# A change to a kernel

A Trainium2 kernel in raw Bass. Each change is traced through the code before it is run; then its result is given, and at the end why.

## The inputs

From the reference program:

~~~python
kernel_name = 'mk_cond_resid_d4_seqx_r4_5d671f'
~~~

The reference program's inputs, by name, type and shape:

~~~text
x: float32 [128, 64, 1024]
cond_128: float32 [128, 128]
fside_S_0: float32 [64]
L0_cond_weight: float32 [64, 16, 9]
L0_cond_c_weight: float32 [64, 128]
L1_cond_W0: float32 [128, 128]
L1_cond_b0: float32 [128]
L1_cond_W1: float32 [128, 128]
L1_cond_b1: float32 [128]
L1_cond_W2: float32 [128, 8]
L1_cond_b2: float32 [8]
L1_cond_weight: float32 [8, 64, 64, 1]
L1_cond_bias_k: float32 [8, 64]
L2_cond_W0: float32 [128, 128]
L2_cond_b0: float32 [128]
L2_cond_W1: float32 [128, 128]
L2_cond_b1: float32 [128]
L2_cond_W2: float32 [128, 8]
L2_cond_b2: float32 [8]
L2_cond_weight: float32 [8, 64, 64, 1]
L2_cond_bias_k: float32 [8, 64]
L3_cond_W0: float32 [128, 128]
L3_cond_b0: float32 [128]
L3_cond_W1: float32 [128, 128]
L3_cond_b1: float32 [128]
L3_cond_W2: float32 [128, 8]
L3_cond_b2: float32 [8]
L3_cond_weight: float32 [8, 64, 64, 1]
L3_cond_bias_k: float32 [8, 64]
~~~

## The kernel

This version passes the check below. Parts that the changes do not touch are left out, as marked.

~~~python
from contextlib import ExitStack
import numpy as np
import concourse.bass as bass
from concourse import mybir
F32 = mybir.dt.float32
F32R = mybir.dt.float32r
ALU = mybir.AluOpType
ACT = mybir.ActivationFunctionType
AX_X = mybir.AxisListType.X
B, C, L = 128, 64, 1024
G, CG = 4, 16
TAPS, PAD = 9, 4
PH = 8
J = L // PH
QP = PH // 2
JX = J + 1
S = 4
NQ = B // S
PR = S // 2
D = 128
K = 8
KR = K + 1
PARTS = 4
NL = 3
N = S * J
NH = C // 2
NG = 4
TG = NH // NG
NTAB = NL * TG
BIAS_TURNS = (5, 13)
BIAS_PRODUCTS = (7, 15)
CONV_AFTER = {3: (1, 0), 6: (1, 1), 9: (1, 2), 12: (1, 3), 16: (2, 0), 20: (2, 1)}
CH = 12
CW = NL * NH * 2 * C // CH
NET = dict(cond=B, w0=NL * D, b01=2 * NL, cw=C, fcol=1, w1=NL * D, w2=NL * K)
KEPT = dict(ident=128, parity=2)
ROW = dict(frow=C, b2=NL * K)
TOEP = dict(toep=2 * G * 128, eye_tap=2 * 128)
def columns(tile, widths):
    out, at = {}, 0
    for name, n in widths.items():
        out[name] = tile[:, at:at + n]
        at += n
    return out
def cond_resid_kernel(nc, x_h, net_h, kept_h, row_h, toep_h, mixrow_h, mats_h, out_h):
    with ExitStack() as ctx:
        def sb(name, shape, dt=F32):
            return ctx.enter_context(nc.sbuf_tensor(name, shape, dt))
        def sem(name):
            return ctx.enter_context(nc.semaphore(name))
        bank = [ctx.enter_context(nc.psum_tensor(f"bank{i}", [128, 512], F32)) for i in range(8)]
        conv_ps, mix_ps = bank[0:4], bank[4:6]
        pair_ps, comp_ps = bank[6], bank[7]
        table = [sb(f"table{n}", [128, B // 2, C]) for n in range(NL)]
        early = columns(table[2][:].rearrange("p b c -> p (b c)"), dict(net=sum(NET.values()), mixrow=NL * K * C))
        net = early["net"]
        mixrow = early["mixrow"][0:C + 1].rearrange("p (n m) -> p n m", n=NL)
        kept = sb("kept", [128, sum(KEPT.values())])
        row = sb("row", [1, sum(ROW.values())])
        part = columns(net, NET)
        cond, cw = part["cond"], part["cw"]
        ident, parity = columns(kept, KEPT).values()
        w0, w1, w2 = (part[n].rearrange("p (n m) -> p n m", n=NL) for n in ("w0", "w1", "w2"))
        b01 = part["b01"].rearrange("p (t n) -> p t n", t=2)
        fcol = part["fcol"][0:C, :]
        frow, b2 = columns(row, ROW).values()
        toep_hi = sb("toep_hi", [128, 2, G, 128], F32R)
        toep_lo = sb("toep_lo", [128, 2, G, 128], F32R)
        mixtab = sb("mixtab", [128, NL, NH, 2 * C], F32R)
        ones = sb("ones", [1, B])
        top = sb("top", [B, NL])
        expo = sb("expo", [B, NL, K])
        total = sb("total", [B, NL])
        recip = sb("recip", [B, NL])
        att = sb("att", [B, NL, K])
# ... lines 76 to 78 left out
        vrow = sb("vrow", [B, C])
        vcol = sb("vcol", [C + 1, B])
# ... lines 81 to 86 left out
        out_sb = sb("out_sb", [128, 2, S, QP * J])
        y_sb, y_hi, y_lo = (mixtab[:, n].rearrange("p (r h s) j -> p r h s j", r=2, h=QP) for n in range(NL))
        y_sb = y_sb.bitcast(F32)
        mats = x_sb[:, 1].rearrange("p g s j -> p (g s j)")[0:KR * CH, 0:CW]
        mats_hi = conv_sb[:, 1].rearrange("p g n -> p (g n)")[0:KR * CH, 0:CW].bitcast(F32R)
        mats_lo = out_sb[:, 0].rearrange("p s n -> p (s n)")[0:KR * CH, 0:CW].bitcast(F32R)
        second = columns(out_sb[:, 1].rearrange("p s n -> p (s n)"), dict(TOEP, hid1=NL * B, hid2=NL * B))
        toep, eye_tap = second["toep"], second["eye_tap"]
        toep_all = out_sb[:, 1].rearrange("p s n -> p (s n)")[:, 0:sum(TOEP.values())]
        hid1, hid2 = (second[n].rearrange("p (n b) -> p n b", n=NL) for n in ("hid1", "hid2"))
        a1_pair = sb("a1_pair", [128, 2, PR, C])
# ... lines 98 to 100 left out
        mix_f = sb("mix_f", [128, S * G, 2, CG])
        mix_hi = sb("mix_hi", [128, 2, S, 128], F32R)
        mix_lo = sb("mix_lo", [128, 2, S, 128], F32R)
        net_in, kept_in, toep_in, mats_in, mixrow_in, tab_in = (
            sem(n) for n in ("net_in", "kept_in", "toep_in", "mats_in", "mixrow_in", "tab_in"))
        mats_hi_set, mats_lo_set, parts_zero, parts_set = (
            sem(n) for n in ("mats_hi_set", "mats_lo_set", "parts_zero", "parts_set"))
        mixtab_zero = sem("mixtab_zero")
        x_in = [sem("x_in0"), sem("x_in1")]
        stored = [sem("stored0"), sem("stored1")]
        ones_set, toep_set, zeros_set = sem("ones_set"), sem("toep_set"), sem("zeros_set")
        hid1_ps, hid1_set, hid2_ps, hid2_set = sem("hid1_ps"), sem("hid1_set"), sem("hid2_ps"), sem("hid2_set")
        c0_ps, c0_set = sem("c0_ps"), sem("c0_set")
        logit_ps, centred, exp_set, att_set = sem("logit_ps"), sem("centred"), sem("exp_set"), sem("att_set")
        softmax_chain, bias_chain = sem("softmax_chain"), sem("bias_chain")
# ... lines 116 to 118 left out
        toep_hi_set, toep_lo_set = sem("toep_hi_set"), sem("toep_lo_set")
# ... lines 120 to 123 left out
        mixf_set, mixhi_set, mixlo_set = sem("mixf_set"), sem("mixhi_set"), sem("mixlo_set")
        mix_done, out_act, out_dve = sem("mix_done"), sem("out_act"), sem("out_dve")
        def shared(t):
            return t % 4 != 3
        def dve_banks(t):
            return sum(shared(u) for u in range(t))
        PEEL = 4
        def wait(eng, s, value):
            if not isinstance(value, int) or value > 0:
                eng.wait_ge(s, value)
        block = ctx.enter_context(nc.Block())
        @block.sync
        def _(sp):
            def load(q, par):
                sp.dma_start(x_sb[:, par].rearrange("p g s j -> p (g s j)"),
                             x_h[bass.ds(q * 128, 128), :]).then_inc(x_in[par], 16)
            def store(q, par):
                sp.wait_ge(out_act, 2 * q + 2)
                sp.wait_ge(out_dve, 2 * q + 2)
                sp.dma_start(out_h[bass.ds(q * 128, 128), :],
                             out_sb[:, par].rearrange("p s n -> p (s n)")).then_inc(stored[par], 16)
            def move(q, par, g):
                if g == 0:
                    wait(sp, ylo_set, q - 1)
                sp.wait_ge(conv_out, 4 * q + g + 1)
                sp.dma_start(y_sb[32 * g:32 * g + 32, par].rearrange("p h s j -> p h (s j)"),
                             conv_sb[:, par, g, :]).then_inc(moved[par], 16)
            sp.dma_start(net, net_h).then_inc(net_in, 16)
            sp.dma_start(kept[:], kept_h).then_inc(kept_in, 16)
            sp.dma_start(row[:], row_h).then_inc(net_in, 16)
            sp.dma_start(toep_all, toep_h).then_inc(toep_in, 16)
            sp.dma_start(mats, mats_h).then_inc(mats_in, 16)
            load(0, 0)
            sp.dma_start(mixrow, mixrow_h).then_inc(mixrow_in, 16)
            sp.wait_ge(mixtab_zero, 2)
            for i, (src, ready) in enumerate(((mats_hi, mats_hi_set), (mats_lo, mats_lo_set))):
                sp.wait_ge(ready, 1)
                for j in range(2):
                    rows = slice(KR * (2 * i + j), KR * (2 * i + j + 1))
                    dst = mixtab[rows].rearrange("k n c m -> k (n c m)").rearrange("k (c n) -> k c n", c=CH)
                    sp.dma_start(dst.bitcast(F32), src.bitcast(F32)).then_inc(tab_in, 16)
            load(1, 1)
            sp.wait_ge(xhi_set, 1)
            sp.wait_ge(xlo_set, 1)
            load(2, 0)
            sp.wait_ge(tab_ps, TG)
            for g in range(G):
                move(0, 0, g)
            def step(q, par):
                if not isinstance(q, int) or q + 2 < NQ:
                    sp.wait_ge(xhi_set, q + 1)
                    sp.wait_ge(xlo_set, q + 1)
                    load(q + 2, par)
                move(q, par, 0)
                if not isinstance(q, int) or q >= 3:
                    store(q - 3, 1 - par)
                for g in range(1, G):
                    move(q, par, g)
            for q in range(1, PEEL):
                step(q, q % 2)
            with sp.Fori(PEEL // 2, NQ // 2 - 1) as it:
                step(2 * it, 0)
                step(2 * it + 1, 1)
            step(NQ - 2, 0)
            step(NQ - 1, 1)
            for q in range(NQ - 3, NQ):
                store(q, q % 2)
            for par in range(2):
                sp.wait_ge(stored[par], 16 * (NQ // 2))
        @block.gpsimd
        def _(pool):
            nc.gpsimd.memset(mixtab[:, 1:].bitcast(F32), 0.0).then_inc(mixtab_zero, 1)
            nc.gpsimd.memset(ones[:], 1.0).then_inc(ones_set, 1)
            nc.gpsimd.memset(vcol[:], 1.0).then_inc(ones_set, 1)
            nc.gpsimd.memset(att_pad[:].bitcast(F32), 0.0).then_inc(parts_zero, 1)
            pool.wait_ge(parts_zero, 1)
            nc.gpsimd.memset(att_parts[:, :, 0::2, K:KR].bitcast(F32), 1.0).then_inc(parts_zero, 1)
            nc.gpsimd.memset(a2_diag[:], 0.0).then_inc(zeros_set, 1)
            nc.gpsimd.memset(a3_diag[:], 0.0).then_inc(zeros_set, 1)
            pool.wait_ge(zeros_set, 2)
            def lower_mats(q, par):
                wait(pool, a21_ps, q - 1)
                wait(pool, a3_in, 2 * q if not isinstance(q, int) or q > 1 else 0)
                here = bass.ds(PR * q, PR)
                wait(pool, pair_in, 3 * q)
                nc.gpsimd.tensor_copy(a1_pair[:, par], table[0][:, here, :]).then_inc(pair_in, 1)
                for h in range(2):
                    rows = slice(C * h, C * h + C)
                    pool.wait_ge(pair_in, 3 * q + h + 1)
                    nc.gpsimd.tensor_copy(a2_diag[rows, par, :, C * h:C * h + C],
                                          table[1][rows, here, :]).then_inc(pair_in, 1)
            def upper_mats(q, par):
                wait(pool, comp_done, q - 1)
                pool.wait_ge(pair_in, 3 * q + 3)
                here = bass.ds(PR * q, PR)
                for h in range(2):
                    rows = slice(C * h, C * h + C)
                    wait(pool, a3_in, 2 * q + h)
                    nc.gpsimd.tensor_copy(a3_diag[rows, par, :, C * h:C * h + C],
                                          table[2][rows, here, :]).then_inc(a3_in, 1)
            def tables_full(t):
                pool.wait_ge(tab_act, t)
                pool.wait_ge(tab_dve, dve_banks(t))
            tables_full(2 * TG)
            lower_mats(0, 0)
            lower_mats(1, 1)
            pool.wait_ge(pair_in, 6)
            tables_full(NTAB)
            upper_mats(0, 0)
            upper_mats(1, 1)
            def step(q, par):
                lower_mats(q, par)
                upper_mats(q, par)
            for q in range(2, PEEL):
                step(q, q % 2)
            with pool.Fori(PEEL // 2, NQ // 2) as it:
                step(2 * it, 0)
                step(2 * it + 1, 1)
        @block.tensor
        def _(pe):
            mm = nc.tensor.matmul
            def conv(q, par, g):
                if g == 0:
                    pe.wait_ge(xhi_set, q + 1)
                    pe.wait_ge(xlo_set, q + 1)
                wait(pe, conv_out, 4 * q + g - 3)
                o = conv_ps[g][:, :].rearrange("p (s j) -> p s j", s=S)
                for i, (w, v) in enumerate(((toep_hi, x_hi), (toep_lo, x_hi), (toep_hi, x_lo))):
                    for d in range(2):
                        last = mm(o, w[:, d, g, :], v[:, par, g, :, d:d + J], start=i + d == 0, stop=i + d == 3)
                last.then_inc(conv_done, 1)
            def compose_lower(q, par):
                pe.wait_ge(pair_in, 3 * q + 3)
                wait(pe, a21_set, 2 * q)
                for pr in range(PR):
                    last = mm(pair_ps[:, C * pr:C * pr + C], a2_diag[:, par, pr, :], a1_pair[:, par, pr, :],
                              start=True, stop=True)
                last.then_inc(a21_ps, 1)
            def compose_upper(q, par):
                pe.wait_ge(a21_set, 2 * q + 2)
                pe.wait_ge(a3_in, 2 * q + 2)
                wait(pe, mixf_set, 2 * q)
                for pr in range(PR):
                    last = mm(comp_ps[:, 128 * pr:128 * pr + 128],
                              a21_dup[:, par, pr].rearrange("p g r i -> p (g r i)"), a3_diag[:, par, pr, :],
                              start=True, stop=True)
                last.then_inc(comp_done, 1)
            def mix(q, par, s):
                if s == 0:
                    pe.wait_ge(yhi_set, q + 1)
                    pe.wait_ge(ylo_set, q + 1)
                    pe.wait_ge(mixlo_set, q + 1)
                wait(pe, out_dve if s % 2 else out_act, 2 * q + s // 2)
                m_hi, m_lo = mix_hi[:, par, s, :], mix_lo[:, par, s, :]
                v_hi, v_lo = y_hi[:, par, :, s, :], y_lo[:, par, :, s, :]
                o = mix_ps[s % 2][:, :].rearrange("p (h j) -> p h j", h=QP)
                mm(o, m_hi, v_hi, start=True, stop=False)
                mm(o, m_lo, v_hi, start=False, stop=False)
                mm(o, m_hi, v_lo, start=False, stop=True).then_inc(mix_done, 1)
            pe.wait_ge(net_in, 32)
            pe.wait_ge(ones_set, 2)
            for n in range(NL):
                last = mm(bank[4][:, B * n:B * n + B], w0[:, n, :], cond, start=True, stop=True)
            last.then_inc(hid1_ps, 1)
            mm(bank[5][:, 0:C], cond, cw, start=True, stop=False)
            mm(bank[5][:, 0:C], ones[:], frow, start=False, stop=True).then_inc(c0_ps, 1)
            mm(bank[6][0:C, 0:B], cw, cond, start=True, stop=True).then_inc(c0_ps, 1)
            pe.wait_ge(hid1_set, NL)
            for n in range(NL):
                last = mm(bank[7][:, B * n:B * n + B], w1[:, n, :], hid1[:, n, :], start=True, stop=True)
            last.then_inc(hid2_ps, 1)
            pe.wait_ge(hid2_set, NL)
            for n in range(NL):
                o = bank[4][:, K * n:K * n + K]
                mm(o, hid2[:, n, :], w2[:, n, :], start=True, stop=False)
                last = mm(o, ones[:], b2[:, K * n:K * n + K], start=False, stop=True)
            last.then_inc(logit_ps, 1)
            pe.wait_ge(toep_hi_set, 1)
            pe.wait_ge(toep_lo_set, 1)
            conv(0, 0, 0)
            conv(0, 0, 1)
            def bias_products(n):
                if n == 0:
                    pe.wait_ge(mixrow_in, 16)
                    pe.wait_ge(c0_set, 2)
                else:
                    pe.wait_ge(vcol_set, n)
                mm(bank[5][:, :], vcol[:], mixrow[:, n, :], start=True, stop=True).then_inc(prod_ps, 1)
            def bias_turn(n):
                pe.wait_ge(vrow_set, n + 1)
                nc.tensor.transpose(bank[5][0:C, 0:B], vrow[:], ident).then_inc(vcol_ps, 1)
            bias_products(0)
            pe.wait_ge(parts_set, 2)
            pe.wait_ge(kept_in, 16)
            for n in range(NL):
                last = nc.tensor.transpose(bank[7][:, B * n:B * n + B], att_pad[:, n, :].bitcast(F32), ident)
            last.then_inc(att_t_ps, 1)
            conv(0, 0, 2)
            conv(0, 0, 3)
            pe.wait_ge(att_t_set, 1)
            pe.wait_ge(tab_in, 16 * PARTS)
            t_bank = [bank[4], bank[6], bank[7]]
            for t in range(NTAB):
# ... lines 327 to 330 left out
                for i in range(NG):
                    last = mm(t_bank[t % 3][:, B * i:B * i + B], mixtab[:, n, NG * c + i, :], att_t[:, n, :],
                              start=True, stop=True)
                last.then_inc(tab_ps, 1)
                if t in CONV_AFTER:
                    q, g = CONV_AFTER[t]
# ... lines 337 to 346 left out
            nc.tensor.transpose(bank[5][:, 0:B], vdup[:].rearrange("b g r o -> b (g r o)"),
                                ident).then_inc(vcol_ps, 1)
            conv(2, 0, 2)
            conv(2, 0, 3)
            pe.wait_ge(tab_act, NTAB)
            pe.wait_ge(tab_dve, dve_banks(NTAB))
            compose_lower(0, 0)
            compose_upper(0, 0)
            compose_lower(1, 1)
            mix(0, 0, 0)
            pe.wait_ge(vcol_set, NL)
            mix(0, 0, 1)
            compose_upper(1, 1)
            mix(0, 0, 2)
            mix(0, 0, 3)
            def step(q, par):
                for g in range(G):
                    conv(q, par, g)
                    if g == 0:
                        compose_lower(q - 1, 1 - par)
                    mix(q - 2, par, g)
                    if g == 1:
                        compose_upper(q - 1, 1 - par)
            step(3, 1)
            with pe.Fori(PEEL // 2, NQ // 2) as it:
                step(2 * it, 0)
                step(2 * it + 1, 1)
# ... lines 374 to 382 left out
        def _(act):
            def x_high(q, it, par):
                act.wait_ge(x_in[par], 16 * it + 16)
                wait(act, conv_done, 4 * q - 4)
                nc.scalar.activation(x_hi[:, par].rearrange("p g s j -> p (g s j)"),
                                     x_sb[:, par].rearrange("p g s j -> p (g s j)"), ACT.Copy).then_inc(xhi_set, 1)
            def conv_copy(q, it, par, g):
                act.wait_ge(conv_done, 4 * q + g + 1)
                if g == 0:
                    wait(act, moved[par], 16 * G * it)
                nc.scalar.activation(conv_sb[:, par, g, :], conv_ps[g][:, :], ACT.Copy).then_inc(conv_out, 1)
            def a21_copy(q, par):
                act.wait_ge(a21_ps, q + 1)
                wait(act, comp_done, q - 1)
                for pr in range(PR):
                    src = pair_ps[:, C * pr:C * pr + C].rearrange("p (g o i) -> p g o i", g=G, o=1)
                    nc.scalar.activation(a21_dup[:, par, pr], src.to_broadcast([128, G, 2, CG]),
                                         ACT.Copy).then_inc(a21_set, 1)
            def mix_high(q, par):
                act.wait_ge(mixf_set, 2 * q + 2)
                nc.scalar.activation(mix_hi[:, par].rearrange("p s n -> p (s n)"),
                                     mix_f[:].rearrange("p a r o -> p (a r o)"), ACT.Copy).then_inc(mixhi_set, 1)
            def finish(q, it, par, s):
                act.wait_ge(mix_done, 4 * q + s + 1)
                if s == 0:
                    wait(act, stored[par], 16 * it)
                nc.scalar.activation(out_sb[:, par, s, :], mix_ps[s % 2][:, :], ACT.Identity,
                                     bias=beta[:, bass.ds(S * q + s, 1)]).then_inc(out_act, 1)
            act.wait_ge(hid1_ps, 1)
            for n in range(NL):
                nc.scalar.activation(hid1[:, n, :], bank[4][:, B * n:B * n + B], ACT.Gelu,
                                     bias=b01[:, 0, n:n + 1]).then_inc(hid1_set, 1)
            act.wait_ge(toep_set, 1)
            nc.scalar.activation(toep_hi[:].rearrange("p d g m -> p (d g m)"), toep,
                                 ACT.Copy).then_inc(toep_hi_set, 1)
            act.wait_ge(hid2_ps, 1)
            for n in range(NL):
                nc.scalar.activation(hid2[:, n, :], bank[7][:, B * n:B * n + B], ACT.Gelu,
                                     bias=b01[:, 1, n:n + 1]).then_inc(hid2_set, 1)
            act.wait_ge(mats_in, 16)
            nc.scalar.activation(mats_hi, mats, ACT.Copy).then_inc(mats_hi_set, 1)
            x_high(0, 0, 0)
            act.wait_ge(centred, 1)
            nc.scalar.activation(expo[:], expo[:], ACT.Exp).then_inc(exp_set, 1)
            conv_copy(0, 0, 0, 0)
            conv_copy(0, 0, 0, 1)
            act.wait_ge(att_t_ps, 1)
            nc.scalar.activation(att_t[:], bank[7][:, 0:NL * B].rearrange("k (n b) -> k n b", n=NL),
                                 ACT.Copy).then_inc(att_t_set, 1)
            conv_copy(0, 0, 0, 2)
            conv_copy(0, 0, 0, 3)
            x_high(1, 0, 1)
            def table_bank(t):
                n, c = divmod(t, TG)
                act.wait_ge(tab_ps, t + 1)
                for half in range(1 if shared(t) else 2):
                    src = t_bank[t % 3][C * half:C * half + C, :].rearrange("m (i p h) -> m p i h", i=NG, h=2)
                    at = NH * half + NG * c
                    for h in range(2):
                        last = nc.scalar.activation(table[n][C * h:C * h + C, :, at:at + NG],
                                                    src[:, :, :, h], ACT.Copy)
                last.then_inc(tab_act, 1)
            t_bank = [bank[4], bank[6], bank[7]]
            for t in range(NTAB):
                table_bank(t)
                if t - 1 in CONV_AFTER:
                    q, g = CONV_AFTER[t - 1]
                    conv_copy(q, q // 2, q % 2, g)
                if t == TG:
                    x_high(2, 1, 0)
                if t - 1 in BIAS_TURNS:
                    act.wait_ge(vcol_ps, BIAS_TURNS.index(t - 1) + 1)
                    nc.scalar.activation(vcol[0:C, :], bank[5][0:C, 0:B], ACT.Copy).then_inc(vcol_set, 1)
            a21_copy(0, 0)
            conv_copy(2, 1, 0, 2)
            conv_copy(2, 1, 0, 3)
            act.wait_ge(vcol_ps, NL)
            nc.scalar.activation(beta[:], bank[5][:, 0:B], ACT.Copy).then_inc(vcol_set, 1)
            x_high(3, 1, 1)
            mix_high(0, 0)
            a21_copy(1, 1)
            act.wait_ge(vcol_set, NL)
            finish(0, 0, 0, 0)
            mix_high(1, 1)
            finish(0, 0, 0, 2)
            def step(q, it, par, it_next):
                if not isinstance(q, int) or q + 1 < NQ:
                    x_high(q + 1, it_next, 1 - par)
                conv_copy(q, it, par, 0)
                a21_copy(q - 1, 1 - par)
                finish(q - 2, it - 1, par, 0)
                conv_copy(q, it, par, 1)
                conv_copy(q, it, par, 2)
                mix_high(q - 1, 1 - par)
                finish(q - 2, it - 1, par, 2)
                conv_copy(q, it, par, 3)
            step(3, 1, 1, 2)
            with act.Fori(PEEL // 2, NQ // 2 - 1) as it:
                step(2 * it, it, 0, it)
                step(2 * it + 1, it, 1, it + 1)
# ... lines 483 to 491 left out
        def _(dve):
            def x_low(q, par):
                dve.wait_ge(xhi_set, q + 1)
                wait(dve, conv_done, 4 * q - 4)
                nc.vector.tensor_tensor(x_lo[:, par].rearrange("p g s j -> p (g s j)"),
                                        x_sb[:, par].rearrange("p g s j -> p (g s j)"),
                                        x_hi[:, par].rearrange("p g s j -> p (g s j)").bitcast(F32),
                                        ALU.subtract).then_inc(xlo_set, 1)
            def y_high(q, it, par):
                dve.wait_ge(moved[par], 16 * G * it + 16 * G)
                wait(dve, mix_done, 4 * q - 4)
                v, hi = (t[:, par].rearrange("p h s j -> p (h s j)") for t in (y_sb, y_hi))
                nc.vector.tensor_copy(hi, v).then_inc(yhi_set, 1)
            def y_low(q, par):
                dve.wait_ge(yhi_set, q + 1)
                v, hi, lo = (t[:, par].rearrange("p h s j -> p (h s j)") for t in (y_sb, y_hi, y_lo))
                nc.vector.tensor_tensor(lo, v, hi.bitcast(F32), ALU.subtract).then_inc(ylo_set, 1)
            def mix_full(q):
                dve.wait_ge(comp_done, q + 1)
                src = comp_ps[:, 0:S * C].rearrange("p (a o) -> p a o", o=CG)
                for r in range(2):
                    nc.vector.tensor_scalar(mix_f[:, :, r, :], src, parity[:, r:r + 1], None,
                                            ALU.mult).then_inc(mixf_set, 1)
            def mix_low(q, par):
                dve.wait_ge(mixhi_set, q + 1)
                nc.vector.tensor_tensor(mix_lo[:, par].rearrange("p s n -> p (s n)"),
                                        mix_f[:].rearrange("p a r o -> p (a r o)"),
                                        mix_hi[:, par].rearrange("p s n -> p (s n)").bitcast(F32),
                                        ALU.subtract).then_inc(mixlo_set, 1)
            def finish(q, it, par, s):
                dve.wait_ge(mix_done, 4 * q + s + 1)
                if s == 1:
                    wait(dve, stored[par], 16 * it)
                nc.vector.tensor_scalar(out_sb[:, par, s, :], mix_ps[s % 2][:, :],
                                        beta[:, bass.ds(S * q + s, 1)], None, ALU.add).then_inc(out_dve, 1)
            def bias_sum(n):
                dve.wait_ge(prod_ps, n + 1)
                if n == 0:
                    dve.wait_ge(att_set, 1)
                for k in range(K):
                    if n + k:
                        dve.wait_ge(bias_chain, n * K + k)
                    ins = nc.vector.scalar_tensor_tensor(
                        out=vrow[:], in0=bank[5][:, C * k:C * k + C], scalar=att[:, n, k:k + 1], in1=vrow[:],
                        op0=ALU.mult, op1=ALU.add).then_inc(bias_chain, 1)
                dve.wait_ge(bias_chain, n * K + K)
                if n < NL - 1:
                    nc.vector.tensor_copy(top[:, 0:1], vrow[:, 0:1]).then_inc(vrow_set, 1)
                else:
                    src = vrow[:].rearrange("b (g o i) -> b g o i", g=G, o=1)
                    nc.vector.tensor_copy(vdup[:], src.to_broadcast([B, G, 2, CG])).then_inc(vrow_set, 1)
            nc.vector.memset(mixtab[:, 0].bitcast(F32), 0.0).then_inc(mixtab_zero, 1)
            dve.wait_ge(toep_in, 16)
            taps = toep.rearrange("p (d g m) -> p d g m", d=2, g=G)
            eyes = eye_tap.rearrange("p (d o m) -> p d o m", d=2, o=1)
            nc.vector.tensor_tensor(taps, taps, eyes.to_broadcast([128, 2, G, 128]), ALU.add).then_inc(toep_set, 1)
            dve.wait_ge(c0_ps, 2)
            nc.vector.tensor_copy(vrow[:], bank[5][:, 0:C]).then_inc(c0_set, 1)
            dve.wait_ge(ones_set, 2)
            nc.vector.tensor_scalar(vcol[0:C, :], bank[6][0:C, 0:B], fcol, None, ALU.add).then_inc(c0_set, 1)
            dve.wait_ge(toep_hi_set, 1)
            nc.vector.tensor_tensor(toep_lo[:].rearrange("p d g m -> p (d g m)"), toep,
                                    toep_hi[:].rearrange("p d g m -> p (d g m)").bitcast(F32),
                                    ALU.subtract).then_inc(toep_lo_set, 1)
            dve.wait_ge(mats_hi_set, 1)
            nc.vector.tensor_tensor(mats_lo, mats, mats_hi.bitcast(F32),
                                    ALU.subtract).then_inc(mats_lo_set, 1)
            x_low(0, 0)
            logits = bank[4][:, 0:NL * K].rearrange("b (n k) -> b n k", n=NL)
            dve.wait_ge(logit_ps, 1)
            nc.vector.tensor_reduce(top[:], logits, AX_X, ALU.max).then_inc(softmax_chain, 1)
            dve.wait_ge(softmax_chain, 1)
            nc.vector.tensor_tensor(expo[:], logits, top[:].unsqueeze(2).to_broadcast([B, NL, K]),
                                    ALU.subtract).then_inc(centred, 1)
            dve.wait_ge(exp_set, 1)
            nc.vector.tensor_reduce(total[:], expo[:], AX_X, ALU.add).then_inc(softmax_chain, 1)
            dve.wait_ge(softmax_chain, 2)
            nc.vector.reciprocal(recip[:], total[:]).then_inc(softmax_chain, 1)
            dve.wait_ge(softmax_chain, 3)
            nc.vector.tensor_tensor(att[:], expo[:], recip[:].unsqueeze(2).to_broadcast([B, NL, K]),
                                    ALU.mult).then_inc(att_set, 1)
            dve.wait_ge(parts_zero, 2)
            dve.wait_ge(att_set, 1)
            twice = att[:].unsqueeze(2).to_broadcast([B, NL, 2, K])
            high = att_parts[:, :, 0::2, 0:K]
            nc.vector.tensor_copy(high, twice).then_inc(parts_set, 1)
            dve.wait_ge(parts_set, 1)
            nc.vector.tensor_tensor(att_parts[:, :, 1::2, 0:K], twice, high.bitcast(F32),
                                    ALU.subtract).then_inc(parts_set, 1)
            bias_sum(0)
            x_low(1, 1)
            def table_bank(t):
                n, c = divmod(t, TG)
                dve.wait_ge(tab_ps, t + 1)
                src = t_bank[t % 3][C:2 * C, :].rearrange("m (i p h) -> m p i h", i=NG, h=2)
                at = NH + NG * c
                for h in range(2):
                    last = nc.vector.tensor_copy(table[n][C * h:C * h + C, :, at:at + NG], src[:, :, :, h])
                last.then_inc(tab_dve, 1)
            t_bank = [bank[4], bank[6], bank[7]]
            for t in range(NTAB):
                if shared(t):
                    table_bank(t)
                if t == TG + 1:
                    x_low(2, 0)
                if t - 1 in BIAS_PRODUCTS:
                    bias_sum(BIAS_PRODUCTS.index(t - 1) + 1)
            y_high(0, 0, 0)
            y_low(0, 0)
            x_low(3, 1)
            mix_full(0)
            mix_low(0, 0)
            dve.wait_ge(vcol_set, NL)
            finish(0, 0, 0, 1)
            y_high(1, 0, 1)
# ... lines 607 to 609 left out
            finish(0, 0, 0, 3)
            def step(q, it, par, it_prev):
                if not isinstance(q, int) or q + 1 < NQ:
                    x_low(q + 1, 1 - par)
                y_high(q - 1, it_prev, 1 - par)
                finish(q - 2, it - 1, par, 1)
                mix_full(q - 1)
                y_low(q - 1, 1 - par)
                mix_low(q - 1, 1 - par)
                finish(q - 2, it - 1, par, 3)
# ... lines 620 to 633 left out
def toeplitz(weight):
    w = weight.reshape(G, CG, CG, TAPS)
    out = np.zeros((CG, PH, 2, G, 2, CG, QP), weight.dtype)
    for p in range(PH):
        for n in range(PH):
            for d in range(2):
                tap = p + PH * d - n
                if 0 <= tap < TAPS:
                    out[:, p, d, :, n % 2, :, n // 2] = w[:, :, :, tap].transpose(2, 0, 1)
    return out.reshape(128, 2, G, 128)
def kernel(**inputs):
# ... lines 645 to 660 left out
    def table_rows(w, m_is_out):
        w = np.concatenate([w, eye[None]])
        w = w if m_is_out else w.transpose(0, 2, 1)
        return w.reshape(KR, C, 2, NH).transpose(0, 3, 2, 1)
    def pack(parts, widths):
        parts = [np.asarray(parts[n]).reshape(-1, w) for n, w in widths.items()]
        rows = max(len(p) for p in parts)
        return np.concatenate([np.pad(p, ((0, rows - len(p)), (0, 0))) for p in parts], 1)
    ws = [a[p + "weight"].reshape(K, C, C) for p in mixes]
    net = {
        "cond": a["cond_128"].T,
        "w0": np.stack([a[p + "W0"] for p in mixes], 1),
        "w1": np.stack([a[p + "W1"] for p in mixes], 1),
        "w2": np.stack([a[p + "W2"] for p in mixes], 1),
        "b01": np.stack([np.stack([a[p + b] for p in mixes], 1) for b in ("b0", "b1")], 1),
# ... lines 676 to 691 left out
    for name, v in arrays.items():
        v = np.ascontiguousarray(v)
        sent[f"in_{name}"] = v
        args.append(nc.dram_tensor(f"in_{name}", v.shape, mybir.dt.from_np(v.dtype), kind="ExternalInput").ap())
    args.append(nc.dram_tensor("out", (NQ * 128, S * QP * J), F32, kind="ExternalOutput").ap())
# ... lines 697 to 700 left out
~~~

## The check

Each version is built for the chip and then run in the instruction-level simulator with its race detector on. The run must end, and the outputs must be finite and agree with the reference within bounds. A version can fail by a data race, a semaphore race, a deadlock, NaN or inf, wrong values, a read of memory that it has not written, or a refusal by the build. The simulator fills memory that was never written with NaN and refuses most reads of bytes that still belong to an earlier tile. The race detector takes semaphore waits and drains, with what follows from them, as order. Queue order serves between TensorE's matmuls and transposes, except in the row-tile case below; on another engine it does not order a compute instruction's write after an earlier compute instruction's read, whatever the distance. It also counts as data races, when nothing orders them, two engines on one PSUM bank and 32-partition quadrant, reads included; two matmuls from different row tiles of one tiling mode into one bank and quadrant; and two Pool instructions in which different Q7 cores both read or both write the same 16 partitions, the cores being counted from each operand's start partition. A wait on an engine's compute instruction covers its earlier compute instructions. Most reads of SBUF or PSUM bytes last written under another tensor's name are refused, padding included.

## Change 1, to the kernel above

~~~diff
--- before.py
+++ after.py
@@ -29,10 +29,12 @@
 NTAB = NL * TG
 BIAS_TURNS = (5, 13)
 BIAS_PRODUCTS = (7, 15)
-CONV_AFTER = {3: (1, 0), 6: (1, 1), 9: (1, 2), 12: (1, 3), 16: (2, 0), 20: (2, 1)}
+CONV_AFTER = {0: (0, 1), 2: (0, 2), 4: (0, 3), 6: (1, 0), 8: (1, 1), 10: (1, 2), 12: (1, 3), 15: (2, 0), 18: (2, 1)}
+SPLIT_AT = {2: 1, 9: 2, 16: 3}
 CH = 12
 CW = NL * NH * 2 * C // CH
 NET = dict(cond=B, w0=NL * D, b01=2 * NL, cw=C, fcol=1, w1=NL * D, w2=NL * K)
+FIRST = NET["cond"] + NET["w0"] + NET["b01"]
 KEPT = dict(ident=128, parity=2)
 ROW = dict(frow=C, b2=NL * K)
 TOEP = dict(toep=2 * G * 128, eye_tap=2 * 128)
@@ -51,6 +53,7 @@
         bank = [ctx.enter_context(nc.psum_tensor(f"bank{i}", [128, 512], F32)) for i in range(8)]
         conv_ps, mix_ps = bank[0:4], bank[4:6]
         pair_ps, comp_ps = bank[6], bank[7]
+        hid1_bank, hid2_bank = (bank[4], bank[6], bank[7]), bank[1:4]
         table = [sb(f"table{n}", [128, B // 2, C]) for n in range(NL)]
         early = columns(table[2][:].rearrange("p b c -> p (b c)"), dict(net=sum(NET.values()), mixrow=NL * K * C))
         net = early["net"]
@@ -90,6 +93,7 @@
         mats = x_sb[:, 1].rearrange("p g s j -> p (g s j)")[0:KR * CH, 0:CW]
         mats_hi = conv_sb[:, 1].rearrange("p g n -> p (g n)")[0:KR * CH, 0:CW].bitcast(F32R)
         mats_lo = out_sb[:, 0].rearrange("p s n -> p (s n)")[0:KR * CH, 0:CW].bitcast(F32R)
+        vadd = out_sb[:, 0].rearrange("p s n -> p (s n)")[:, CW:CW + C]
         second = columns(out_sb[:, 1].rearrange("p s n -> p (s n)"), dict(TOEP, hid1=NL * B, hid2=NL * B))
         toep, eye_tap = second["toep"], second["eye_tap"]
         toep_all = out_sb[:, 1].rearrange("p s n -> p (s n)")[:, 0:sum(TOEP.values())]
@@ -101,8 +105,8 @@
         mix_f = sb("mix_f", [128, S * G, 2, CG])
         mix_hi = sb("mix_hi", [128, 2, S, 128], F32R)
         mix_lo = sb("mix_lo", [128, 2, S, 128], F32R)
-        net_in, kept_in, toep_in, mats_in, mixrow_in, tab_in = (
-            sem(n) for n in ("net_in", "kept_in", "toep_in", "mats_in", "mixrow_in", "tab_in"))
+        net0_in, net_in, kept_in, toep_in, mats_in, mixrow_in, tab_in = (
+            sem(n) for n in ("net0_in", "net_in", "kept_in", "toep_in", "mats_in", "mixrow_in", "tab_in"))
         mats_hi_set, mats_lo_set, parts_zero, parts_set = (
             sem(n) for n in ("mats_hi_set", "mats_lo_set", "parts_zero", "parts_set"))
         mixtab_zero = sem("mixtab_zero")
@@ -124,7 +128,7 @@
         mixf_set, mixhi_set, mixlo_set = sem("mixf_set"), sem("mixhi_set"), sem("mixlo_set")
         mix_done, out_act, out_dve = sem("mix_done"), sem("out_act"), sem("out_dve")
         def shared(t):
-            return t % 4 != 3
+            return t % 6 != 5
         def dve_banks(t):
             return sum(shared(u) for u in range(t))
         PEEL = 4
@@ -148,12 +152,13 @@
                 sp.wait_ge(conv_out, 4 * q + g + 1)
                 sp.dma_start(y_sb[32 * g:32 * g + 32, par].rearrange("p h s j -> p h (s j)"),
                              conv_sb[:, par, g, :]).then_inc(moved[par], 16)
-            sp.dma_start(net, net_h).then_inc(net_in, 16)
+            sp.dma_start(net[:, 0:FIRST], net_h[:, 0:FIRST]).then_inc(net0_in, 16)
+            sp.dma_start(net[:, FIRST:], net_h[:, FIRST:]).then_inc(net_in, 16)
+            sp.dma_start(row[:], row_h).then_inc(net_in, 16)
+            sp.dma_start(mats, mats_h).then_inc(mats_in, 16)
+            sp.dma_start(toep_all, toep_h).then_inc(toep_in, 16)
+            load(0, 0)
             sp.dma_start(kept[:], kept_h).then_inc(kept_in, 16)
-            sp.dma_start(row[:], row_h).then_inc(net_in, 16)
-            sp.dma_start(toep_all, toep_h).then_inc(toep_in, 16)
-            sp.dma_start(mats, mats_h).then_inc(mats_in, 16)
-            load(0, 0)
             sp.dma_start(mixrow, mixrow_h).then_inc(mixrow_in, 16)
             sp.wait_ge(mixtab_zero, 2)
             for i, (src, ready) in enumerate(((mats_hi, mats_hi_set), (mats_lo, mats_lo_set))):
@@ -192,9 +197,9 @@
                 sp.wait_ge(stored[par], 16 * (NQ // 2))
         @block.gpsimd
         def _(pool):
-            nc.gpsimd.memset(mixtab[:, 1:].bitcast(F32), 0.0).then_inc(mixtab_zero, 1)
             nc.gpsimd.memset(ones[:], 1.0).then_inc(ones_set, 1)
             nc.gpsimd.memset(vcol[:], 1.0).then_inc(ones_set, 1)
+            nc.gpsimd.memset(mixtab[:, 1:].bitcast(F32), 0.0).then_inc(mixtab_zero, 1)
             nc.gpsimd.memset(att_pad[:].bitcast(F32), 0.0).then_inc(parts_zero, 1)
             pool.wait_ge(parts_zero, 1)
             nc.gpsimd.memset(att_parts[:, :, 0::2, K:KR].bitcast(F32), 1.0).then_inc(parts_zero, 1)
@@ -280,28 +285,23 @@
                 mm(o, m_hi, v_hi, start=True, stop=False)
                 mm(o, m_lo, v_hi, start=False, stop=False)
                 mm(o, m_hi, v_lo, start=False, stop=True).then_inc(mix_done, 1)
+            pe.wait_ge(net0_in, 16)
+            for n in range(NL):
+                mm(hid1_bank[n][:, 0:B], w0[:, n, :], cond, start=True, stop=True).then_inc(hid1_ps, 1)
             pe.wait_ge(net_in, 32)
+            for n in range(NL):
+                pe.wait_ge(hid1_set, n + 1)
+                mm(hid2_bank[n][:, 0:B], w1[:, n, :], hid1[:, n, :], start=True, stop=True).then_inc(hid2_ps, 1)
             pe.wait_ge(ones_set, 2)
+            logits = bank[4][:, 0:NL * K]
+            mm(logits, ones[:], b2, start=True, stop=False)
             for n in range(NL):
-                last = mm(bank[4][:, B * n:B * n + B], w0[:, n, :], cond, start=True, stop=True)
-            last.then_inc(hid1_ps, 1)
+                pe.wait_ge(hid2_set, n + 1)
+                mm(logits[:, K * n:K * n + K], hid2[:, n, :], w2[:, n, :], start=False,
+                   stop=n == NL - 1).then_inc(logit_ps, 1)
             mm(bank[5][:, 0:C], cond, cw, start=True, stop=False)
             mm(bank[5][:, 0:C], ones[:], frow, start=False, stop=True).then_inc(c0_ps, 1)
             mm(bank[6][0:C, 0:B], cw, cond, start=True, stop=True).then_inc(c0_ps, 1)
-            pe.wait_ge(hid1_set, NL)
-            for n in range(NL):
-                last = mm(bank[7][:, B * n:B * n + B], w1[:, n, :], hid1[:, n, :], start=True, stop=True)
-            last.then_inc(hid2_ps, 1)
-            pe.wait_ge(hid2_set, NL)
-            for n in range(NL):
-                o = bank[4][:, K * n:K * n + K]
-                mm(o, hid2[:, n, :], w2[:, n, :], start=True, stop=False)
-                last = mm(o, ones[:], b2[:, K * n:K * n + K], start=False, stop=True)
-            last.then_inc(logit_ps, 1)
-            pe.wait_ge(toep_hi_set, 1)
-            pe.wait_ge(toep_lo_set, 1)
-            conv(0, 0, 0)
-            conv(0, 0, 1)
             def bias_products(n):
                 if n == 0:
                     pe.wait_ge(mixrow_in, 16)
@@ -312,14 +312,15 @@
             def bias_turn(n):
                 pe.wait_ge(vrow_set, n + 1)
                 nc.tensor.transpose(bank[5][0:C, 0:B], vrow[:], ident).then_inc(vcol_ps, 1)
-            bias_products(0)
             pe.wait_ge(parts_set, 2)
             pe.wait_ge(kept_in, 16)
             for n in range(NL):
                 last = nc.tensor.transpose(bank[7][:, B * n:B * n + B], att_pad[:, n, :].bitcast(F32), ident)
             last.then_inc(att_t_ps, 1)
-            conv(0, 0, 2)
-            conv(0, 0, 3)
+            bias_products(0)
+            pe.wait_ge(toep_hi_set, 1)
+            pe.wait_ge(toep_lo_set, 1)
+            conv(0, 0, 0)
             pe.wait_ge(att_t_set, 1)
             pe.wait_ge(tab_in, 16 * PARTS)
             t_bank = [bank[4], bank[6], bank[7]]
@@ -347,27 +348,29 @@
             nc.tensor.transpose(bank[5][:, 0:B], vdup[:].rearrange("b g r o -> b (g r o)"),
                                 ident).then_inc(vcol_ps, 1)
             conv(2, 0, 2)
-            conv(2, 0, 3)
             pe.wait_ge(tab_act, NTAB)
             pe.wait_ge(tab_dve, dve_banks(NTAB))
             compose_lower(0, 0)
+            conv(2, 0, 3)
             compose_upper(0, 0)
             compose_lower(1, 1)
+            conv(3, 1, 0)
             mix(0, 0, 0)
             pe.wait_ge(vcol_set, NL)
             mix(0, 0, 1)
             compose_upper(1, 1)
             mix(0, 0, 2)
             mix(0, 0, 3)
-            def step(q, par):
+            def step(q, par, done=0):
                 for g in range(G):
-                    conv(q, par, g)
+                    if g >= done:
+                        conv(q, par, g)
                     if g == 0:
                         compose_lower(q - 1, 1 - par)
                     mix(q - 2, par, g)
                     if g == 1:
                         compose_upper(q - 1, 1 - par)
-            step(3, 1)
+            step(3, 1, done=1)
             with pe.Fori(PEEL // 2, NQ // 2) as it:
                 step(2 * it, 0)
                 step(2 * it + 1, 1)
@@ -408,30 +411,26 @@
                     wait(act, stored[par], 16 * it)
                 nc.scalar.activation(out_sb[:, par, s, :], mix_ps[s % 2][:, :], ACT.Identity,
                                      bias=beta[:, bass.ds(S * q + s, 1)]).then_inc(out_act, 1)
-            act.wait_ge(hid1_ps, 1)
             for n in range(NL):
-                nc.scalar.activation(hid1[:, n, :], bank[4][:, B * n:B * n + B], ACT.Gelu,
+                act.wait_ge(hid1_ps, n + 1)
+                if n == 0:
+                    act.wait_ge(net0_in, 16)
+                nc.scalar.activation(hid1[:, n, :], hid1_bank[n][:, 0:B], ACT.Gelu,
                                      bias=b01[:, 0, n:n + 1]).then_inc(hid1_set, 1)
+            for n in range(NL):
+                act.wait_ge(hid2_ps, n + 1)
+                nc.scalar.activation(hid2[:, n, :], hid2_bank[n][:, 0:B], ACT.Gelu,
+                                     bias=b01[:, 1, n:n + 1]).then_inc(hid2_set, 1)
             act.wait_ge(toep_set, 1)
             nc.scalar.activation(toep_hi[:].rearrange("p d g m -> p (d g m)"), toep,
                                  ACT.Copy).then_inc(toep_hi_set, 1)
-            act.wait_ge(hid2_ps, 1)
-            for n in range(NL):
-                nc.scalar.activation(hid2[:, n, :], bank[7][:, B * n:B * n + B], ACT.Gelu,
-                                     bias=b01[:, 1, n:n + 1]).then_inc(hid2_set, 1)
-            act.wait_ge(mats_in, 16)
-            nc.scalar.activation(mats_hi, mats, ACT.Copy).then_inc(mats_hi_set, 1)
-            x_high(0, 0, 0)
             act.wait_ge(centred, 1)
             nc.scalar.activation(expo[:], expo[:], ACT.Exp).then_inc(exp_set, 1)
-            conv_copy(0, 0, 0, 0)
-            conv_copy(0, 0, 0, 1)
+            x_high(0, 0, 0)
             act.wait_ge(att_t_ps, 1)
             nc.scalar.activation(att_t[:], bank[7][:, 0:NL * B].rearrange("k (n b) -> k n b", n=NL),
                                  ACT.Copy).then_inc(att_t_set, 1)
-            conv_copy(0, 0, 0, 2)
-            conv_copy(0, 0, 0, 3)
-            x_high(1, 0, 1)
+            conv_copy(0, 0, 0, 0)
             def table_bank(t):
                 n, c = divmod(t, TG)
                 act.wait_ge(tab_ps, t + 1)
@@ -448,27 +447,29 @@
                 if t - 1 in CONV_AFTER:
                     q, g = CONV_AFTER[t - 1]
                     conv_copy(q, q // 2, q % 2, g)
-                if t == TG:
-                    x_high(2, 1, 0)
+                if t in SPLIT_AT:
+                    q = SPLIT_AT[t]
+                    x_high(q, q // 2, q % 2)
                 if t - 1 in BIAS_TURNS:
                     act.wait_ge(vcol_ps, BIAS_TURNS.index(t - 1) + 1)
                     nc.scalar.activation(vcol[0:C, :], bank[5][0:C, 0:B], ACT.Copy).then_inc(vcol_set, 1)
+            conv_copy(2, 1, 0, 2)
             a21_copy(0, 0)
-            conv_copy(2, 1, 0, 2)
             conv_copy(2, 1, 0, 3)
             act.wait_ge(vcol_ps, NL)
             nc.scalar.activation(beta[:], bank[5][:, 0:B], ACT.Copy).then_inc(vcol_set, 1)
-            x_high(3, 1, 1)
+            a21_copy(1, 1)
             mix_high(0, 0)
-            a21_copy(1, 1)
+            conv_copy(3, 1, 1, 0)
             act.wait_ge(vcol_set, NL)
             finish(0, 0, 0, 0)
             mix_high(1, 1)
             finish(0, 0, 0, 2)
-            def step(q, it, par, it_next):
+            def step(q, it, par, it_next, done=0):
                 if not isinstance(q, int) or q + 1 < NQ:
                     x_high(q + 1, it_next, 1 - par)
-                conv_copy(q, it, par, 0)
+                if not done:
+                    conv_copy(q, it, par, 0)
                 a21_copy(q - 1, 1 - par)
                 finish(q - 2, it - 1, par, 0)
                 conv_copy(q, it, par, 1)
@@ -476,7 +477,7 @@
                 mix_high(q - 1, 1 - par)
                 finish(q - 2, it - 1, par, 2)
                 conv_copy(q, it, par, 3)
-            step(3, 1, 1, 2)
+            step(3, 1, 1, 2, done=1)
             with act.Fori(PEEL // 2, NQ // 2 - 1) as it:
                 step(2 * it, it, 0, it)
                 step(2 * it + 1, it, 1, it + 1)
@@ -526,43 +527,40 @@
                                         beta[:, bass.ds(S * q + s, 1)], None, ALU.add).then_inc(out_dve, 1)
             def bias_sum(n):
                 dve.wait_ge(prod_ps, n + 1)
-                if n == 0:
-                    dve.wait_ge(att_set, 1)
-                for k in range(K):
-                    if n + k:
-                        dve.wait_ge(bias_chain, n * K + k)
-                    ins = nc.vector.scalar_tensor_tensor(
-                        out=vrow[:], in0=bank[5][:, C * k:C * k + C], scalar=att[:, n, k:k + 1], in1=vrow[:],
-                        op0=ALU.mult, op1=ALU.add).then_inc(bias_chain, 1)
-                dve.wait_ge(bias_chain, n * K + K)
+                terms = mix_f[:].rearrange("b g r i -> b (g r i)").rearrange("b (k c) -> b k c", k=K)
+                nc.vector.tensor_tensor(terms, bank[5][:, :].rearrange("b (k c) -> b k c", k=K),
+                                        att[:, n, :].unsqueeze(2).to_broadcast([B, K, C]),
+                                        ALU.mult).then_inc(bias_chain, 1)
+                dve.wait_ge(bias_chain, 3 * n + 1)
+                nc.vector.tensor_reduce(vadd, terms.rearrange("b k c -> b c k"), AX_X,
+                                        ALU.add).then_inc(bias_chain, 1)
+                dve.wait_ge(bias_chain, 3 * n + 2)
+                nc.vector.tensor_tensor(vrow[:], vrow[:], vadd, ALU.add).then_inc(bias_chain, 1)
+                dve.wait_ge(bias_chain, 3 * n + 3)
                 if n < NL - 1:
                     nc.vector.tensor_copy(top[:, 0:1], vrow[:, 0:1]).then_inc(vrow_set, 1)
                 else:
                     src = vrow[:].rearrange("b (g o i) -> b g o i", g=G, o=1)
                     nc.vector.tensor_copy(vdup[:], src.to_broadcast([B, G, 2, CG])).then_inc(vrow_set, 1)
             nc.vector.memset(mixtab[:, 0].bitcast(F32), 0.0).then_inc(mixtab_zero, 1)
+            dve.wait_ge(mats_in, 16)
+            nc.vector.tensor_copy(mats_hi, mats).then_inc(mats_hi_set, 1)
+            dve.wait_ge(mats_hi_set, 1)
+            nc.vector.tensor_tensor(mats_lo, mats, mats_hi.bitcast(F32), ALU.subtract).then_inc(mats_lo_set, 1)
             dve.wait_ge(toep_in, 16)
             taps = toep.rearrange("p (d g m) -> p d g m", d=2, g=G)
             eyes = eye_tap.rearrange("p (d o m) -> p d o m", d=2, o=1)
             nc.vector.tensor_tensor(taps, taps, eyes.to_broadcast([128, 2, G, 128]), ALU.add).then_inc(toep_set, 1)
-            dve.wait_ge(c0_ps, 2)
-            nc.vector.tensor_copy(vrow[:], bank[5][:, 0:C]).then_inc(c0_set, 1)
-            dve.wait_ge(ones_set, 2)
-            nc.vector.tensor_scalar(vcol[0:C, :], bank[6][0:C, 0:B], fcol, None, ALU.add).then_inc(c0_set, 1)
+            logits = bank[4][:, 0:NL * K].rearrange("b (n k) -> b n k", n=NL)
+            dve.wait_ge(logit_ps, NL)
+            nc.vector.tensor_reduce(top[:], logits, AX_X, ALU.max).then_inc(softmax_chain, 1)
+            dve.wait_ge(softmax_chain, 1)
+            nc.vector.tensor_tensor(expo[:], logits, top[:].unsqueeze(2).to_broadcast([B, NL, K]),
+                                    ALU.subtract).then_inc(centred, 1)
             dve.wait_ge(toep_hi_set, 1)
             nc.vector.tensor_tensor(toep_lo[:].rearrange("p d g m -> p (d g m)"), toep,
                                     toep_hi[:].rearrange("p d g m -> p (d g m)").bitcast(F32),
                                     ALU.subtract).then_inc(toep_lo_set, 1)
-            dve.wait_ge(mats_hi_set, 1)
-            nc.vector.tensor_tensor(mats_lo, mats, mats_hi.bitcast(F32),
-                                    ALU.subtract).then_inc(mats_lo_set, 1)
-            x_low(0, 0)
-            logits = bank[4][:, 0:NL * K].rearrange("b (n k) -> b n k", n=NL)
-            dve.wait_ge(logit_ps, 1)
-            nc.vector.tensor_reduce(top[:], logits, AX_X, ALU.max).then_inc(softmax_chain, 1)
-            dve.wait_ge(softmax_chain, 1)
-            nc.vector.tensor_tensor(expo[:], logits, top[:].unsqueeze(2).to_broadcast([B, NL, K]),
-                                    ALU.subtract).then_inc(centred, 1)
             dve.wait_ge(exp_set, 1)
             nc.vector.tensor_reduce(total[:], expo[:], AX_X, ALU.add).then_inc(softmax_chain, 1)
             dve.wait_ge(softmax_chain, 2)
@@ -578,8 +576,13 @@
             dve.wait_ge(parts_set, 1)
             nc.vector.tensor_tensor(att_parts[:, :, 1::2, 0:K], twice, high.bitcast(F32),
                                     ALU.subtract).then_inc(parts_set, 1)
+            dve.wait_ge(c0_ps, 2)
+            nc.vector.tensor_copy(vrow[:], bank[5][:, 0:C]).then_inc(c0_set, 1)
+            dve.wait_ge(ones_set, 2)
+            nc.vector.tensor_scalar(vcol[0:C, :], bank[6][0:C, 0:B], fcol, None, ALU.add).then_inc(c0_set, 1)
+            x_low(0, 0)
+            dve.wait_ge(c0_set, 2)
             bias_sum(0)
-            x_low(1, 1)
             def table_bank(t):
                 n, c = divmod(t, TG)
                 dve.wait_ge(tab_ps, t + 1)
@@ -592,13 +595,14 @@
             for t in range(NTAB):
                 if shared(t):
                     table_bank(t)
-                if t == TG + 1:
-                    x_low(2, 0)
+                if t - 1 in SPLIT_AT:
+                    q = SPLIT_AT[t - 1]
+                    x_low(q, q % 2)
+                if t == NTAB - 3:
+                    y_high(0, 0, 0)
                 if t - 1 in BIAS_PRODUCTS:
                     bias_sum(BIAS_PRODUCTS.index(t - 1) + 1)
-            y_high(0, 0, 0)
             y_low(0, 0)
-            x_low(3, 1)
             mix_full(0)
             mix_low(0, 0)
             dve.wait_ge(vcol_set, NL)
~~~

### Trace

1. Hunks in order.
- `CONV_AFTER` gains three q = 0 entries; `SPLIT_AT` places `x_high`/`x_low` for q = 1, 2, 3 at t = 2, 9, 16; `FIRST` = 128 + 384 + 6 = 518.
- `hid1_bank` = banks 4, 6, 7; `hid2_bank` = banks 1 to 3.
- `vadd` = `out_sb[:, 0]` columns 1024:1088 (`CW` = 3·32·128/12 = 1024).
- New semaphore `net0_in`; `shared` becomes `t % 6 != 5`.
- SP: `net` loaded in two DMAs, loads reordered.
- Pool: the `mixtab` memset moves after `ones` and `vcol`.
- PE: prelude reordered, one logits group in bank 4, `conv(2, 0, 3)` moved, `conv(3, 1, 0)` peeled.
- ACT: per-n waits, the `mats_hi` copy leaves, `x_high` and `conv_copy` move.
- DVE: `bias_sum` rewritten through `mix_f` and `vadd`; `mats_hi` copy arrives; `c0` copies later; `x_low` by `SPLIT_AT`; `y_high(0, 0, 0)` at t = 21.

2. Loads. `cond`, `w0`, `b01` are columns 0:518, covered by `pe.wait_ge(net0_in, 16)` and `act.wait_ge(net0_in, 16)`. `net_in` gets two increments of 16 and is waited at 32, which covers `cw`, `fcol`, `w1`, `w2`, `frow`, `b2`. DVE reads `fcol` after `c0_ps >= 2`, which follows that PE wait.

3. Prelude banks. Is a bank rewritten under a reader?
- Bank 4: `mm(logits, ones[:], b2, ...)` follows `pe.wait_ge(hid1_set, 3)`, so all three Gelu reads of banks 4, 6, 7 are done.
- The first logits matmul covers 24 columns on 128 partitions with `start=True`; the three later ones add onto set bits. DVE waits `logit_ps >= NL`, the third increment.
- Bank 5: `bias_products(0)` waits `c0_set >= 2`. DVE reaches both `c0` copies after `parts_set`, needing `c0_ps`, which PE gives earlier, and `ones_set`, from Pool's first two memsets. No cycle.
- Banks 1 to 3: first rewritten by `conv(0, 0, 1)`, after `hid2_set >= 3`.
- Table trips t = 0, 1, 2 write banks 4, 6, 7 after `att_t_set`, `parts_set` and `c0_set`, which cover the softmax, `vcol` and `att_t` reads.

4. New DVE operands. `terms` is `mix_f` as [128, 8, 64], 512 columns, matching `bank[5]`; one input is PSUM, one SBUF. `vadd` starts at column 1024, past `mats_lo` (0:1024), and is written before it is read. `bias_chain` counts 1, 2, 3 for n = 0 and 7, 8, 9 for n = 2, matching `3 * n + 1..3`. `dve.wait_ge(c0_set, 2)` orders the `vrow` copy before the add, and the earlier `dve.wait_ge(att_set, 1)` covers `att`. `mix_full(0)` overwrites `mix_f` after `bias_chain >= 9`. ACT's `finish(0, 0, 0, 0)` writes columns 0:512, and `finish(0, 0, 0, 2)`, which covers `vadd`, follows `vcol_set >= NL`, downstream of `vrow_set`.

5. Semaphore totals. `conv_done` increments run q0 g0, then t = 0, 2, 4 (q0), 6, 8, 10, 12 (q1), 15, 18 (q2), then g2, g3, then q3 g0: index 4q + g holds. `x_high(1)` at t = 2 waits `x_in[1] >= 16` with no conv wait. `x_high(2)` at t = 9 waits `conv_done >= 4` (t = 4). `x_high(3)` at t = 16 is `x_high(3, 1, 1)`: it waits `x_in[1] >= 32`, which needs `load(3, 1)`.

6. What precedes `load(3, 1)`? SP runs `load(2, 0)`, `sp.wait_ge(tab_ps, TG)`, `move(0, 0, 0..3)`, then `step(1, 1)`: waits `xhi_set >= 2`, `xlo_set >= 2`, then `load(3, 1)`. `move(0, 0, 3)` needs `conv_out >= 4`, given by ACT at t = 5. `xlo_set` reaches 2 at DVE t = 3. All of this precedes ACT t = 16, so the wait is met and no cycle forms here.

7. `move(0, 0, g)` writes `y_sb`, which is `mixtab[:, 0]`, read by trips t = 0..7; `tab_ps >= 8` still closes it. `move(1, 1, 0)` writes the other half of the same view, after `load(3, 1)`; its `wait(sp, ylo_set, 0)` is empty. `move(2, 0, 0)` waits `ylo_set >= 1`, after the DVE table loop.

8. `y_high(0, 0, 0)` moves to t == 21. It writes `y_hi[:, 0]`; `y_hi` is `mixtab[:, 1]`, half r = 0, that is `mixtab[:, 1, 0:16, :]`, read as the stationary operand by trips t = 8..11. Its own waits are `moved[0] >= 64` and an empty `mix_done` wait. `shared(21)` is true (21 % 6 = 3), so `table_bank(21)` has just waited `tab_ps >= 22`, covering trips 8..15. The WAR is closed. `y_low(0, 0)` writes `mixtab[:, 2]` half 0, read by t = 16..19; `shared(23)` is false, so DVE's last wait is `tab_ps >= 23` at t = 22, sufficient.

9. Aliases of the early buffers.
- `x_sb[:, 1]` holds `mats`. `load(1, 1)` follows SP's waits on `mats_hi_set` and `mats_lo_set`, now both DVE increments; both readers are covered.
- `conv_sb[:, 1]` holds `mats_hi`, read by the `tab_in` DMAs. `conv_copy(1, 0, 1, 0)` at ACT t = 7 follows `tab_ps`, hence `tab_in >= 64`.
- `table[2]` holds `net` and `mixrow`, overwritten from t = 16. `bias_products(2)` at t = 15 reads `mixrow`; its placement sits in omitted lines 337 to 346 and is unchanged.

10. `x_hi`/`x_lo` reuse. `x_low(2, 0)` at DVE t = 10 waits `xhi_set >= 3` and `conv_done >= 4`. `x_low(3, 1)` at t = 17 waits `xhi_set >= 4`, `conv_done >= 8` (t = 12). Is there a cycle with PE? `conv(1, 1, 0)` at t = 6 needs `xlo_set >= 2` (DVE t = 3); `conv(2, 0, 0)` at t = 15 needs 3 (t = 10). Both come earlier. `conv_copy(2, 1, 0, 0)` at ACT t = 16 waits `moved[0] >= 64`, met after t = 7.

11. Table bank reuse under the new `shared`. The per-trip PE waits are in omitted lines 327 to 330 and cannot be traced; the printed uses, `dve_banks(16)` = 14 and `dve_banks(24)` = 20, follow the function.

12. Tail. PE: `conv(2, 0, 2)`, `compose_lower(0)`, `conv(2, 0, 3)`, `compose_upper(0)`, `compose_lower(1)`, `conv(3, 1, 0)`. ACT matches this order: copy g2, `a21_copy(0)`, copy g3, `beta`, `a21_copy(1)`, `mix_high(0)`, `conv_copy(3, 1, 1, 0)`. That last copy waits `moved[1] >= 64`, from `move(1, 1, g)`, long issued. `mix(0, 0, 0)` needs `mixlo_set`, which needs `mix_high(0)`, which sits behind `a21_copy(1)` and `compose_lower(1)`, all ahead on PE. `mix_full(1)` rewriting `mix_f` under `mix_high(0)` is ordered by `mix_low(0)`'s wait on `mixhi_set`; its own line is omitted. `a21_copy(1, 1)` reads bank 6 and writes parity 1 after `a21_ps >= 2`.

13. Same-engine neighbours. On DVE, `top[:, 0:1]` is rewritten in `bias_sum(0)` after the `expo` subtract read it; `exp_set` follows `centred`, which orders them. On Pool the moved memsets cover 128, 1 and 65 partitions of distinct tensors, each from partition 0, so the same cores write the same partitions.

14. Weighing. No printed line shows a cycle, an unordered access or an unwritten read. The riskiest new access is `y_high(0, 0, 0)` writing `mixtab[:, 1]` inside the table loop, closed by `dve.wait_ge(tab_ps, t + 1)` at t = 21. Residual risk lies in the omitted PE waits of the table loop. The version is expected to pass.

Verdict before the run: it passes the check (chance of passing: 77 in 100).

### Result

The version passed the check.

## Why change 1 passed

A near version failed with a data race:

~~~text
PsumBankConflict: PSUM bank conflict (core 0): Activation READ(bank4) and the earlier PE WRITE(bank4) both use PSUM bank 4, partitions 0-31, and nothing orders them: the earlier instruction is PE instruction #3 and engine Activation is only synchronized with PE instructions through #1.
Prior Instruction I-426 :  PE Matmult out=[dt.float32@bank4_set+256:[[512, 128], [1, 128]]] in=[dt.float32@table2_set:[[4096, 128], [1, 128]], dt.float32@table2_set+384:[[4096, 128], [1, 128]]] start_tensor_calc=True stop_tensor_calc=True tile_size=(128, 128) tile_position=(0, 0)  update:S[hid1_ps]++1
[cut]
~~~

From that version to this one:

~~~diff
--- before.py
+++ after.py
@@ -54,4 +54,5 @@
         conv_ps, mix_ps = bank[0:4], bank[4:6]
         pair_ps, comp_ps = bank[6], bank[7]
+        hid1_bank, hid2_bank = (bank[4], bank[6], bank[7]), bank[1:4]
         table = [sb(f"table{n}", [128, B // 2, C]) for n in range(NL)]
         early = columns(table[2][:].rearrange("p b c -> p (b c)"), dict(net=sum(NET.values()), mixrow=NL * K * C))
@@ -287,9 +288,9 @@
             pe.wait_ge(net0_in, 16)
             for n in range(NL):
-                mm(bank[4][:, B * n:B * n + B], w0[:, n, :], cond, start=True, stop=True).then_inc(hid1_ps, 1)
+                mm(hid1_bank[n][:, 0:B], w0[:, n, :], cond, start=True, stop=True).then_inc(hid1_ps, 1)
             pe.wait_ge(net_in, 32)
             for n in range(NL):
                 pe.wait_ge(hid1_set, n + 1)
-                mm(bank[7][:, B * n:B * n + B], w1[:, n, :], hid1[:, n, :], start=True, stop=True).then_inc(hid2_ps, 1)
+                mm(hid2_bank[n][:, 0:B], w1[:, n, :], hid1[:, n, :], start=True, stop=True).then_inc(hid2_ps, 1)
             pe.wait_ge(ones_set, 2)
             logits = bank[4][:, 0:NL * K]
@@ -415,9 +416,9 @@
                 if n == 0:
                     act.wait_ge(net0_in, 16)
-                nc.scalar.activation(hid1[:, n, :], bank[4][:, B * n:B * n + B], ACT.Gelu,
+                nc.scalar.activation(hid1[:, n, :], hid1_bank[n][:, 0:B], ACT.Gelu,
                                      bias=b01[:, 0, n:n + 1]).then_inc(hid1_set, 1)
             for n in range(NL):
                 act.wait_ge(hid2_ps, n + 1)
-                nc.scalar.activation(hid2[:, n, :], bank[7][:, B * n:B * n + B], ACT.Gelu,
+                nc.scalar.activation(hid2[:, n, :], hid2_bank[n][:, 0:B], ACT.Gelu,
                                      bias=b01[:, 1, n:n + 1]).then_inc(hid2_set, 1)
             act.wait_ge(toep_set, 1)
~~~

The tightest place is the prelude. The change replaces one wait behind `last.then_inc(hid1_ps, 1)` with `act.wait_ge(hid1_ps, n + 1)`, so the Gelu for n = 0 may run while PE still writes n = 1 and 2. The line `hid1_bank, hid2_bank = (bank[4], bank[6], bank[7]), bank[1:4]` keeps this right: each n has its own bank.

The deciding rule is in the Trainium skill, "PSUM — Partial Sum Buffer": two engines on one bank and quadrant collide even at disjoint columns. The message applies the same rule.

The near version kept `bank[4][:, B * n:B * n + B]`. I-426 writes `bank4_set+256` (B·2) with operand `table2_set+384` (128 + 2·128, `w0[:, 2, :]`), so it is the n = 2 matmul, PE #3. The reader is synchronized only through #1, which fits `hid1_ps >= 1`; it is likely the first Gelu. The original kernel used the same bank-4 slices, protected because its single increment sat on the last matmul. The `hid2` slices in `bank[7]` had the same shape of fault (not run).

Reuse of banks 4, 6, 7 follows `pe.wait_ge(hid1_set, n + 1)` at 3; banks 1 to 3 follow `hid2_set` at 3. Behaviour on the chip: not run.

The trace in hindsight. One detail in step 1 is wrong: only `x_high` sits at t = 2, 9, 16, while `if t - 1 in SPLIT_AT` puts `x_low` at t = 3, 10, 17, as steps 6 and 10 correctly use. Step 3 came closest to the deciding place: it closed the later reuse of banks 4, 6, 7 and 1 to 3, but did not test the per-n Gelu reads against the `hid1` and `hid2` matmuls still in flight, the access that broke the near version. Step 14 named `y_high(0, 0, 0)` as riskiest instead; its closing wait, `tab_ps >= 22`, is correct. Step 9 (placement of `bias_products(2)`), step 11 (per-trip PE waits) and step 12 (`mix_full(1)`) rested on left-out lines. The pass settles those doubts for the simulator only.

To carry over. When one wait after a group of matmuls is split into per-matmul waits, check that each early PSUM read lies in a bank or quadrant that the later matmuls of the group do not write, or that those matmuls are ordered after the read; disjoint columns of one bank are not enough.
